# A change to a kernel

A Trainium2 kernel in Tile for eight cores. Each change is traced through the code before it is run; then its result is given, and at the end why.

## The inputs

From the reference program:

~~~python
kernel_name = 'mk_flamingo_gated_d1_seqx_r8_c8734d'
~~~

The reference program's inputs, by name, type and shape, before any split over the cores:

~~~text
x: bfloat16 [16, 128, 256]
ctx_2048: bfloat16 [16, 128, 256]
g_xattn: bfloat16 [1]
g_ffn: bfloat16 [1]
L0_xattn_theta_w: bfloat16 [64, 128]
L0_xattn_theta_b: bfloat16 [64]
L0_xattn_phi_w: bfloat16 [64, 128]
L0_xattn_phi_b: bfloat16 [64]
L0_xattn_g_w: bfloat16 [64, 128]
L0_xattn_g_b: bfloat16 [64]
L0_xattn_ln_gamma: bfloat16 [64, 256]
L0_xattn_ln_beta: bfloat16 [64, 256]
L0_xattn_out_w: bfloat16 [128, 64]
L0_xattn_out_b: bfloat16 [128]
L0_ffn_w_gate: bfloat16 [1024, 256]
L0_ffn_w_up: bfloat16 [1024, 256]
L0_ffn_w_down: bfloat16 [256, 1024]
~~~

## The kernel

This version passes the check below. Lines that stand in the diff are not repeated here, as marked.

~~~python
import concourse.tile as tile
from concourse import bass, mybir
from concourse.libnrt import PhysicalAddress, get_dma_mask_from_physical, logical_to_physical_core_id
from concourse.masks import make_identity
F32 = mybir.dt.float32
BF = mybir.dt.bfloat16
I16 = mybir.dt.int16
OP = mybir.AluOpType
ACT = mybir.ActivationFunctionType
AX = mybir.AxisListType
ET = mybir.EngineType
R = 8
ALL = [list(range(8))]
B2 = 2
EPS = 1e-5
def input_shard_spec():
    ax = ("core_a", "core_b", "hbm")
    return {
        "x": (ax, None, None),
        "ctx_2048": (ax, None, None),
        "L0_ffn_w_gate": (ax, None),
        "L0_ffn_w_up": (ax, None),
        "L0_ffn_w_down": (None, ax),
    }
def kernel(tc: tile.TileContext, ins: dict, outs: list) -> None:
    nc = tc.nc
# ... lines 27 to 32 stand in the diff
        tc.tile_pool(name="psB", bufs=1, space=bass.MemoryType.PSUM) as psB,
        tc.tile_pool(name="psX", bufs=1, space=bass.MemoryType.PSUM) as psX,
        tc.tile_pool(name="psG", bufs=4, space=bass.MemoryType.PSUM) as psG,
# ... lines 36 to 336 stand in the diff
                masks = [get_dma_mask_from_physical(phys(r), phys(0)) for r in range(R)]
                if rank == 0:
                    cc.wait_inc(recv, sum(bin(m).count("1") for m in masks[1:]), acquire=[every[:]])
                    continue
                pa0 = PhysicalAddress.from_phys(phys(0), node_id=arm.node_id_4)
                cc.remote_dma(every[:, b, rank, :], fin[:, b, :], remote_sem=recv, pid=pa0.pnc,
# ... lines 343 to 346 stand in the diff
~~~

## The check

Each version is built for the chip and then run in the instruction-level simulator with its race detector on. The run must end, and the outputs must be finite and agree with the reference within bounds. A version can fail by a data race, a semaphore race, a deadlock, NaN or inf, wrong values, a read of memory that it has not written, or a refusal by the build. The simulator fills memory that was never written with NaN and refuses most reads of bytes that still belong to an earlier tile. Tile gives a tile its slot at its first write; tiles of one tag take their slots in the order in which the code first writes them, while other ready work may be reordered; a deadlock over slots is found when the kernel is built.

## Change 1, to the kernel above

~~~diff
--- before.py
+++ after.py
@@ -27,6 +27,7 @@
     out = outs[0]
     V, S, G, T = nc.vector, nc.scalar, nc.gpsimd, nc.tensor
     row = lambda n: ins[n].rearrange("(o p) -> o p", o=1)
+    col = lambda n: ins[n].rearrange("(p o) -> p o", o=1)
     with (
         tc.tile_pool(name="sb", bufs=1) as sb,
         tc.tile_pool(name="psA", bufs=2, space=bass.MemoryType.PSUM) as psA,
@@ -36,301 +37,391 @@
     ):
         def t_(shape, dt, name):
             return sb.tile(shape, dt, name=name)
+        filed = []
+        def at(when, fn, *a, **k):
+            filed.append((when, len(filed), lambda: fn(*a, **k)))
+        P = {}
+        def psum(when, pool, tag, name, shape, dt=F32):
+            def make():
+                P[name] = pool.tile(shape, dt, tag=tag, name=name)
+            filed.append((when - 1e-4, len(filed), make))
+        def at_(when, fn):
+            filed.append((when, len(filed), fn))
         x_sb = t_([128, B2, 256], BF, "x_sb")
         ctx_sb = t_([128, B2, 256], BF, "ctx_sb")
         wtp = t_([128, 128], BF, "wtp")
-        wgu = t_([128, 2, 256], BF, "wgu")
-        wdn = t_([128, 2, 128], BF, "wdn")
+        wraw = t_([128, 3, 256], BF, "wraw")
         gw = t_([64, 128], BF, "gw")
         ow = t_([128, 64], BF, "ow")
         gam = t_([128, 256], BF, "gam")
         bet = t_([128, 256], BF, "bet")
-        brow = t_([1, 320], BF, "brow")
+        gbz = t_([128, 64], BF, "gbz")
+        bcol = t_([128, 3], BF, "bcol")
+        b3 = t_([128, 3], F32, "b3")
         gs = t_([128, 2], BF, "gs")
         ident = t_([128, 128], BF, "ident")
+        ones = t_([128, 128], BF, "ones")
+        avg = t_([128, 64], F32, "avg")
+        epst = t_([128, 1], F32, "epst")
+        k3 = {"a": t_([128, 3, 1], BF, "k3a"), "w": t_([128, 3, 1], BF, "k3w")}
+        nident, i24, ni24 = (t_([128, 128], BF, n) for n in ("nident", "i24", "ni24"))
+        g_sb = t_([128, B2, 2, 65], BF, "g_sb")
+        owT = t_([128, B2, 128], BF, "owT")
+        every = t_([128, B2, R, 256], BF, "every")
+        wT = t_([128, 768], BF, "wT")
+        wall = t_([128, R, 512], BF, "wall")
+        walld = t_([128, R, 256], BF, "walld")
+        wperm = t_([128, 768], BF, "wperm")
         make_identity(nc, ident[:])
         nc.sync.dma_start(x_sb[:], ins["x"].rearrange("b d t -> d b t"))
         nc.sync.dma_start(wtp[0:64, :], ins["L0_xattn_theta_w"][:, :])
         nc.sync.dma_start(wtp[64:128, :], ins["L0_xattn_phi_w"][:, :])
         nc.sync.dma_start(ctx_sb[:], ins["ctx_2048"].rearrange("b d t -> d b t"))
-        nc.sync.dma_start(wgu[:, 0, :], ins["L0_ffn_w_gate"][:, :])
-        nc.sync.dma_start(wgu[:, 1, :], ins["L0_ffn_w_up"][:, :])
-        nc.sync.dma_start(wdn[:], ins["L0_ffn_w_down"].rearrange("(c p) i -> p c i", p=128))
-        G.dma_start(brow[:, 0:64], row("L0_xattn_theta_b"))
-        G.dma_start(brow[:, 64:128], row("L0_xattn_phi_b"))
+        nc.sync.dma_start(wraw[:, 0, :], ins["L0_ffn_w_gate"][:, :])
+        nc.sync.dma_start(wraw[:, 1, :], ins["L0_ffn_w_up"][:, :])
+        nc.sync.dma_start(wraw[:, 2, :].rearrange("p (c i) -> p c i", c=2),
+                          ins["L0_ffn_w_down"].rearrange("(c p) i -> p c i", p=128))
+        V.memset(gbz[:], 0.0)
+        G.dma_start(bcol[0:64, 0:1], col("L0_xattn_theta_b"))
+        G.dma_start(bcol[0:64, 1:2], col("L0_xattn_phi_b"))
         G.dma_start(gw[:], ins["L0_xattn_g_w"][:, :])
-        G.dma_start(brow[:, 128:192], row("L0_xattn_g_b"))
         G.dma_start(gs[:, 0:1], ins["g_xattn"].rearrange("(p o) -> p o", o=1).to_broadcast([128, 1]))
         G.dma_start(gs[:, 1:2], ins["g_ffn"].rearrange("(p o) -> p o", o=1).to_broadcast([128, 1]))
+        G.dma_start(gbz[0:1, :], row("L0_xattn_g_b"))
         nc.sync.dma_start(ow[:], ins["L0_xattn_out_w"][:, :])
-        nc.sync.dma_start(brow[:, 192:320], row("L0_xattn_out_b"))
+        nc.sync.dma_start(bcol[:, 2:3], col("L0_xattn_out_b"))
         for h in range(2):
             nc.sync.dma_start(gam[64 * h:64 * h + 64, :], ins["L0_xattn_ln_gamma"][:, :])
             nc.sync.dma_start(bet[64 * h:64 * h + 64, :], ins["L0_xattn_ln_beta"][:, :])
         S.preload_act_table_set("natural_log_exp_and_others")
-        ones = t_([128, 512], BF, "ones")
         V.memset(ones[:], 1.0)
-        avg = t_([128, 64], F32, "avg")
         V.memset(avg[:], 1.0 / 128)
-        epst = t_([128, 1], F32, "epst")
         V.memset(epst[:], EPS)
-        k3 = {}
         for nm_, top in (("a", 1.875), ("w", 1.5)):
-            k3[nm_] = t_([128, 3, 1], BF, "k3" + nm_)
             for i, v in enumerate((0.25, top, -top)):
                 V.memset(k3[nm_][:, i, :], v)
-        g_sb = t_([128, B2, 2, 65], BF, "g_sb")
         V.memset(g_sb[:, :, :, 64:65], 1.0)
-        nident, i24, ni24 = (t_([128, 128], BF, n) for n in ("nident", "i24", "ni24"))
-        V.tensor_scalar(nident[:], ident[:], -1.0, None, OP.mult)
-        V.tensor_scalar(i24[:], ident[:], 24.0, None, OP.mult)
-        V.tensor_scalar(ni24[:], ident[:], -24.0, None, OP.mult)
-        every = t_([128, B2, R, 256], BF, "every")
-        def limits(u, nb, groups, kk, pre):
-            uf = u.rearrange("p (g j n) -> p g j n", g=groups, j=32)
-            shp = [128, groups, 32, nb]
-            c = t_(shp, BF, pre + "c")
-            t = t_(shp, BF, pre + "t")
-            m = t_([128, groups, 16, nb], BF, pre + "m")
-            lims = t_([128, 3, groups * nb], BF, pre + "lims")
-            V.tensor_scalar(c[:].bitcast(I16), uf.bitcast(I16), 0x7F80, None, OP.bitwise_and)
-            V.tensor_tensor(m[:], c[:, :, 0:16, :], c[:, :, 16:32, :], OP.max)
-            k = 8
-            while k >= 1:
-                V.tensor_tensor(m[:, :, 0:k, :], m[:, :, 0:k, :], m[:, :, k:2 * k, :], OP.max)
-                k //= 2
-            if groups == 1:
-                eb = m[:, 0, 0:1, :].to_broadcast([128, 3, nb])
-                V.tensor_tensor(lims[:], eb, k3[kk][:].to_broadcast([128, 3, nb]), OP.mult)
-            else:
-                eb = m[:, :, 0, :].unsqueeze(1).to_broadcast([128, 3, groups, nb])
-                V.tensor_tensor(lims[:].rearrange("p a (g n) -> p a g n", g=groups), eb,
-                                k3[kk][:].unsqueeze(3).to_broadcast([128, 3, groups, nb]), OP.mult)
-            lim = lambda i: lims[:, i, :].rearrange("p (g o n) -> p g o n", g=groups, o=1).to_broadcast(shp)
-            V.tensor_tensor(c[:], c[:], lim(0), OP.max)
-            V.tensor_tensor(t[:], uf, lim(1), OP.min)
-            V.tensor_tensor(t[:], t[:], lim(2), OP.max)
-            return t, c
-        flat = lambda a: a[:].rearrange("p g j n -> p (g j n)")
-        def quant(u, nb, groups, cmul, kk, pre):
-            t, c = limits(u, nb, groups, kk, pre)
-            V.tensor_scalar(c[:], c[:], cmul, None, OP.mult)
-            V.tensor_tensor(t[:], t[:], c[:], OP.add)
-            return flat(t), flat(c)
-        def qtrans(ps, tf, cf, k, j=None):
-            j = k if j is None else j
-            d = slice(k * 128, (k + 1) * 128)
-            e = slice(j * 128, (j + 1) * 128)
-            T.matmul(ps[:, d], tf[:, e], ident[:], start=True, stop=False)
-            T.matmul(ps[:, d], cf[:, e], nident[:], start=False, stop=True)
+        V.memset(owT[:], 0.0)
+        at(11.85, V.tensor_scalar, nident[:], ident[:], -1.0, None, OP.mult)
+        at(11.86, V.tensor_scalar, i24[:], ident[:], 24.0, None, OP.mult)
+        at(11.87, V.tensor_scalar, ni24[:], ident[:], -24.0, None, OP.mult)
+        class Quant:
+            def __init__(self, u, nb, groups, kk, pre):
+                self.nb, self.groups, self.kk = nb, groups, kk
+                self.uf = u.rearrange("p (g j n) -> p g j n", g=groups, j=32)
+                self.shp = [128, groups, 32, nb]
+                self.c = t_(self.shp, BF, pre + "c")
+                self.t = t_(self.shp, BF, pre + "t")
+                self.m = t_([128, groups, 16, nb], BF, pre + "m")
+                self.lims = t_([128, 3, groups * nb], BF, pre + "lims")
+                self.tf = self.t[:].rearrange("p g j n -> p (g j n)")
+                self.cf = self.c[:].rearrange("p g j n -> p (g j n)")
+            def lim(self, i):
+                return self.lims[:, i, :].rearrange("p (g o n) -> p g o n", g=self.groups, o=1).to_broadcast(self.shp)
+            def mask(self):
+                V.tensor_scalar(self.c[:].bitcast(I16), self.uf.bitcast(I16), 0x7F80, None, OP.bitwise_and)
+            def tree(self, k):
+                c, m = self.c, self.m
+                if k == 16:
+                    V.tensor_tensor(m[:], c[:, :, 0:16, :], c[:, :, 16:32, :], OP.max)
+                else:
+                    V.tensor_tensor(m[:, :, 0:k, :], m[:, :, 0:k, :], m[:, :, k:2 * k, :], OP.max)
+            def limits(self):
+                g, nb, k = self.groups, self.nb, k3[self.kk]
+                if g == 1:
+                    eb = self.m[:, 0, 0:1, :].to_broadcast([128, 3, nb])
+                    V.tensor_tensor(self.lims[:], eb, k[:].to_broadcast([128, 3, nb]), OP.mult)
+                else:
+                    eb = self.m[:, :, 0, :].unsqueeze(1).to_broadcast([128, 3, g, nb])
+                    V.tensor_tensor(self.lims[:].rearrange("p a (g n) -> p a g n", g=g), eb,
+                                    k[:].unsqueeze(3).to_broadcast([128, 3, g, nb]), OP.mult)
+            def cmax(self):
+                V.tensor_tensor(self.c[:], self.c[:], self.lim(0), OP.max)
+            def tmin(self):
+                V.tensor_tensor(self.t[:], self.uf, self.lim(1), OP.min)
+            def tmax(self):
+                V.tensor_tensor(self.t[:], self.t[:], self.lim(2), OP.max)
+            def cmul(self, f):
+                V.tensor_scalar(self.c[:], self.c[:], f, None, OP.mult)
+            def add(self):
+                V.tensor_tensor(self.t[:], self.t[:], self.c[:], OP.add)
+            def small(self, times):
+                at_(times[0], self.mask)
+                for k, w in zip((16, 8, 4, 2, 1), times[1:6]):
+                    at(w, self.tree, k)
+                at_(times[6], self.limits)
+        K4 = [slice(k * 128, (k + 1) * 128) for k in range(4)]
         st = t_([128, B2, 6], F32, "st")
         mv = t_([128, B2, 2], F32, "mv")
         rs = t_([128, B2], F32, "rs")
-        for b in range(B2):
-            V.bn_stats(st[:, b, :], x_sb[:, b, :])
-        for b in range(B2):
-            V.bn_aggr(mv[:, b, :], st[:, b, :])
-        S.activation(rs[:], mv[:, :, 1], ACT.Ln, bias=epst[:])
-        S.activation(rs[:], rs[:], ACT.Exp, scale=-0.5)
         xn = t_([128, B2, 256], BF, "xn")
         for b in range(B2):
-            V.tensor_scalar(xn[:, b, :], x_sb[:, b, :], mv[:, b, 0:1], rs[:, b:b + 1], OP.subtract, OP.mult)
-        aw = psA.tile([128, 512], BF, tag="A", name="aw")
-        T.transpose(aw[:, 0:128], wtp[:], ident[:])
-        T.transpose(aw[:, 128:192], gw[:], ident[0:64, 0:64])
+            at(11.0, V.bn_stats, st[:, b, :], x_sb[:, b, :])
+        for b in range(B2):
+            at(11.7, V.bn_aggr, mv[:, b, :], st[:, b, :])
+        at(12.0, S.activation, rs[:], mv[:, :, 1], ACT.Ln, bias=epst[:])
+        at(12.3, S.activation, rs[:], rs[:], ACT.Exp, scale=-0.5)
+        for b in range(B2):
+            at(12.5 + .1 * b, V.tensor_scalar, xn[:, b, :], x_sb[:, b, :], mv[:, b, 0:1], rs[:, b:b + 1],
+               OP.subtract, OP.mult)
+        at(12.8, V.tensor_copy, b3[0:64, 0:2], bcol[0:64, 0:2])
         wA = t_([128, 192], BF, "wA")
-        S.activation(wA[:, 0:128], aw[:, 0:128], ACT.Copy)
-        S.activation(wA[:, 128:192], aw[:, 128:192], ACT.Copy)
-        thp = psG.tile([64, 512], F32, tag="G", name="thp")
-        T.matmul(thp[:], wA[:, 0:64], ctx_sb[:].rearrange("p b t -> p (b t)"), start=True, stop=False)
-        T.matmul(thp[:], brow[:, 0:64], ones[0:1, :], start=False, stop=True)
+        psum(12.2, psA, "A", "aw", [128, 512], BF)
+        at_(12.2, lambda: T.transpose(P["aw"][:, 0:128], wtp[:], ident[:]))
+        at_(12.4, lambda: S.activation(wA[:, 0:128], P["aw"][:, 0:128], ACT.Copy))
         theta = t_([64, B2, 256], BF, "theta")
-        S.activation(theta[:].rearrange("p b t -> p (b t)"), thp[:], ACT.Copy)
-        php = psG.tile([64, B2, 256], F32, tag="G", name="php")
         phi = t_([64, B2, 256], BF, "phi")
-        gp = psA.tile([128, B2, 2, 64], F32, tag="A", name="gp")
-        for b in range(B2):
-            T.matmul(php[:, b, :], wA[:, 64:128], xn[:, b, :], start=True, stop=False)
-            T.matmul(php[:, b, :], brow[:, 64:128], ones[0:1, 0:256], start=False, stop=True)
-        S.activation(phi[:, 0, :], php[:, 0, :], ACT.Copy)
-        V.tensor_copy(phi[:, 1, :], php[:, 1, :])
-        for b in range(B2):
+        psum(12.65, psG, "G", "thp", [64, 512])
+        at_(12.65, lambda: T.matmul(P["thp"][:], wA[:, 0:64], ctx_sb[:].rearrange("p b t -> p (b t)"),
+                                    start=True, stop=True))
+        at_(13.2, lambda: S.activation(theta[:].rearrange("p b t -> p (b t)"), P["thp"][:], ACT.Identity,
+                                       bias=b3[0:64, 0:1]))
+        psum(13.15, psG, "G", "php", [64, B2, 256])
+        for b in range(B2):
+            at_(13.15 + .2 * b, lambda b=b: T.matmul(P["php"][:, b, :], wA[:, 64:128], xn[:, b, :],
+                                                     start=True, stop=True))
+        at_(13.45, lambda: V.tensor_scalar(phi[:, 0, :], P["php"][:, 0, :], b3[0:64, 1:2], None, OP.add))
+        at_(13.8, lambda: S.activation(phi[:, 1, :], P["php"][:, 1, :], ACT.Identity, bias=b3[0:64, 1:2]))
+        at_(13.6, lambda: T.transpose(P["aw"][:, 128:192], gw[:], ident[0:64, 0:64]))
+        at_(14.2, lambda: S.activation(wA[:, 128:192], P["aw"][:, 128:192], ACT.Copy))
+        for b in range(B2):
+            psum(14.0 + .4 * b, psG, "G", f"sc{b}", [128, 2, 256])
             for k in range(2):
-                T.matmul(gp[:, b, k, :], xn[:, b, k * 128:(k + 1) * 128], wA[:, 128:192], start=True, stop=False)
-                T.matmul(gp[:, b, k, :], ones[0:1, 0:128], brow[:, 128:192], start=False, stop=True)
-        S.activation(g_sb[:, :, :, 0:64], gp[:], ACT.Copy)
+                at_(14.0 + .4 * b, lambda b=b, k=k: T.matmul(P[f"sc{b}"][:, k, :], theta[:, b, k * 128:(k + 1) * 128],
+                                                             phi[:, b, :], start=True, stop=True))
+        psum(15.1, psA, "A", "gp", [128, B2, 2, 64])
+        def gproj(b, k):
+            T.matmul(P["gp"][:, b, k, :], xn[:, b, k * 128:(k + 1) * 128], wA[:, 128:192], start=True, stop=False)
+            T.matmul(P["gp"][:, b, k, :], ones[:], gbz[:], start=False, stop=True)
+        for b in range(B2):
+            for k in range(2):
+                at(15.1, gproj, b, k)
+        at_(15.45, lambda: S.activation(g_sb[:, :, :, 0:64], P["gp"][:], ACT.Copy))
         nm = t_([128, B2, 2], F32, "nm")
         dg = t_([128, B2, 2, 128], BF, "dg")
         pT = t_([128, B2, 2, 256], BF, "pT")
-        tx = psA.tile([128, B2, 2, 65], F32, tag="A", name="tx")
-        scs = []
-        for b in range(B2):
-            sc = psG.tile([128, 2, 256], F32, tag="G", name="sc")
-            for k in range(2):
-                T.matmul(sc[:, k, :], theta[:, b, k * 128:(k + 1) * 128], phi[:, b, :], start=True, stop=True)
-            scs.append(sc)
         rsum = t_([128, B2, 2, 1], F32, "rsum")
         txn = t_([128, B2, 2, 64], BF, "txn")
         st2 = t_([128, B2, 6], F32, "st2")
-        for b in range(B2):
-            V.tensor_reduce(nm[:, b, :], scs[b][:], AX.X, OP.max, negate=True)
-            V.tensor_scalar(dg[:, b, 0, :], ident[:], nm[:, b, 0:1], None, OP.mult)
-            S.activation(dg[:, b, 1, :], ident[:], ACT.Copy, scale=nm[:, b, 1:2])
-            sT = psG.tile([128, 2, 256], F32, tag="G", name="sT")
-            for k in range(2):
-                T.matmul(sT[:, k, :], phi[:, b, k * 128:(k + 1) * 128], theta[:, b, :], start=True, stop=False)
-                for m in range(2):
-                    T.matmul(sT[:, k, m * 128:(m + 1) * 128], ones[:, 0:128], dg[:, b, m, :],
-                             start=False, stop=(m == 1))
-            S.activation(pT[:, b], sT[:], ACT.Exp)
+        mv2 = t_([128, B2, 2], F32, "mv2")
+        def sbase(b, k):
+            T.matmul(P[f"sT{b}"][:, k, :], phi[:, b, k * 128:(k + 1) * 128], theta[:, b, :], start=True, stop=False)
+        def sdiag(b, k):
+            for m in range(2):
+                T.matmul(P[f"sT{b}"][:, k, m * 128:(m + 1) * 128], ones[:], dg[:, b, m, :],
+                         start=False, stop=(m == 1))
+        def txmm(b):
             for m in range(2):
                 for k in range(2):
-                    T.matmul(tx[:, b, m, :], pT[:, b, k, m * 128:(m + 1) * 128], g_sb[:, b, k, :],
+                    T.matmul(P["tx"][:, b, m, :], pT[:, b, k, m * 128:(m + 1) * 128], g_sb[:, b, k, :],
                              start=(k == 0), stop=(k == 1))
-        txs = psA.tile([128, 256], F32, tag="A", name="txs")
-        mv2 = t_([128, B2, 2], F32, "mv2")
-        av = psB.tile([128, 2], F32, tag="B", name="av")
-        for b in range(B2):
-            V.reciprocal(rsum[:, b], tx[:, b, :, 64:65])
-            V.tensor_tensor(txn[:, b], tx[:, b, :, 0:64], rsum[:, b].to_broadcast([128, 2, 64]), OP.mult)
-            V.bn_stats(st2[:, b, :], txn[:, b].rearrange("p m l -> p (m l)"))
-            V.bn_aggr(mv2[:, b, :], st2[:, b, :])
-            V.scalar_tensor_tensor(mv2[:, b, 1:2], mv2[:, b, 0:1], mv2[:, b, 0:1], mv2[:, b, 1:2], OP.mult, OP.add)
+        psum(16.55, psA, "A", "tx", [128, B2, 2, 65])
+        psum(17.3, psA, "A", "txs", [128, 256])
+        psum(18.0, psB, "B", "av", [128, 2])
+        for b, (o, o2) in enumerate(((0, 0), (.85, .8))):
+            at_(14.5 + .8 * b, lambda b=b: V.tensor_reduce(nm[:, b, :], P[f"sc{b}"][:], AX.X, OP.max, negate=True))
+            at_(15.2 + o, lambda b=b: V.tensor_scalar(dg[:, b, 0, :], ident[:], nm[:, b, 0:1], None, OP.mult))
+            at_(15.2 + o, lambda b=b: S.activation(dg[:, b, 1, :], ident[:], ACT.Copy, scale=nm[:, b, 1:2]))
+            psum(14.85 + .9 * b, psG, "G", f"sT{b}", [128, 2, 256])
+            at(14.85 + .9 * b, sbase, b, 0)
+            at(15.5 + o, sdiag, b, 0)
+            at(15.51 + o, sbase, b, 1)
+            at(15.52 + o, sdiag, b, 1)
+            at_(16.0 + o, lambda b=b: S.activation(pT[:, b], P[f"sT{b}"][:], ACT.Exp))
+            at(16.55 + o, txmm, b)
+            at_(16.95 + o, lambda b=b: V.reciprocal(rsum[:, b], P["tx"][:, b, :, 64:65]))
+            at_(16.96 + o, lambda b=b: V.tensor_tensor(txn[:, b], P["tx"][:, b, :, 0:64],
+                                                       rsum[:, b].to_broadcast([128, 2, 64]), OP.mult))
+            at_(17.3 + o, lambda b=b: V.bn_stats(st2[:, b, :], txn[:, b].rearrange("p m l -> p (m l)")))
+            at_(17.6 + o2, lambda b=b: V.bn_aggr(mv2[:, b, :], st2[:, b, :]))
+            at_(17.8 + o2, lambda b=b: V.scalar_tensor_tensor(mv2[:, b, 1:2], mv2[:, b, 0:1], mv2[:, b, 0:1],
+                                                              mv2[:, b, 1:2], OP.mult, OP.add))
             for m in range(2):
-                T.matmul(txs[64 * b:64 * b + 64, m * 128:(m + 1) * 128], txn[:, b, m, :], ident[:],
-                         start=True, stop=True)
-            T.matmul(av[64 * b:64 * b + 64, :], avg[:], mv2[:, b, :], start=True, stop=True)
+                at_(17.35 + o, lambda b=b, m=m: T.matmul(P["txs"][64 * b:64 * b + 64, m * 128:(m + 1) * 128],
+                                                         txn[:, b, m, :], ident[:], start=True, stop=True))
+            at_(18.05 + o, lambda b=b: T.matmul(P["av"][64 * b:64 * b + 64, :], avg[:], mv2[:, b, :],
+                                                start=True, stop=True))
         avs = t_([128, 2], F32, "avs")
-        V.tensor_copy(avs[:], av[:])
         nvr = t_([128, 1], F32, "nvr")
-        V.scalar_tensor_tensor(nvr[:], avs[:, 0:1], avs[:, 0:1], avs[:, 1:2], OP.mult, OP.subtract)
         r2 = t_([128, 1], F32, "r2")
-        S.activation(r2[:], nvr[:], ACT.Ln, bias=epst[:], scale=-1.0)
-        S.activation(r2[:], r2[:], ACT.Exp, scale=-0.5)
         h1 = t_([128, 256], F32, "h1")
         h2 = t_([128, 256], BF, "h2")
-        V.scalar_tensor_tensor(h1[:], txs[:], avs[:, 0:1], gam[:], OP.subtract, OP.mult)
-        V.scalar_tensor_tensor(h2[:], h1[:], r2[:], bet[:], OP.mult, OP.add)
-        V.tensor_scalar(h2[:], h2[:], 0.0, None, OP.max)
+        at_(19.3, lambda: V.tensor_copy(avs[:], P["av"][:]))
+        at(19.4, V.scalar_tensor_tensor, nvr[:], avs[:, 0:1], avs[:, 0:1], avs[:, 1:2], OP.mult, OP.subtract)
+        at(19.7, S.activation, r2[:], nvr[:], ACT.Ln, bias=epst[:], scale=-1.0)
+        at(19.95, S.activation, r2[:], r2[:], ACT.Exp, scale=-0.5)
+        at_(19.6, lambda: V.scalar_tensor_tensor(h1[:], P["txs"][:], avs[:, 0:1], gam[:], OP.subtract, OP.mult))
+        at(20.3, V.scalar_tensor_tensor, h2[:], h1[:], r2[:], bet[:], OP.mult, OP.add)
+        at(20.8, V.tensor_scalar, h2[:], h2[:], 0.0, None, OP.max)
         th = t_([128, 2], F32, "th")
-        S.activation(th[:], gs[:], ACT.Exp, scale=2.0)
-        G.tensor_scalar(th[:], th[:], 1.0, None, OP.add)
-        V.reciprocal(th[:], th[:])
-        G.tensor_scalar(th[:], th[:], -2.0, 1.0, OP.mult, OP.add)
         thh = t_([128, 1], BF, "thh")
         thl = t_([128, 1], F32, "thl")
         thI = t_([128, 2, 128], BF, "thI")
-        tob = t_([1, 128], BF, "tob")
-        owT = t_([128, B2, 128], BF, "owT")
-        V.memset(owT[:], 0.0)
-        G.tensor_copy(thh[:], th[:, 0:1])
-        G.tensor_tensor(thl[:], th[:, 0:1], thh[:], OP.subtract)
-        G.tensor_scalar(thI[:, 0, :], ident[:], th[:, 0:1], None, OP.mult)
-        G.tensor_scalar(thI[:, 1, :], ident[:], thl[:], None, OP.mult)
-        G.tensor_scalar(tob[:], brow[:, 192:320], th[0:1, 0:1], None, OP.mult)
-        owp = psB.tile([128, 128], BF, tag="B", name="owp")
+        tob = t_([128, 1], F32, "tob")
+        at(15.0, S.activation, th[:], gs[:], ACT.Exp, scale=2.0)
+        at(15.1, G.tensor_scalar, th[:], th[:], 1.0, None, OP.add)
+        at(15.95, V.reciprocal, th[:], th[:])
+        at(16.2, G.tensor_scalar, th[:], th[:], -2.0, 1.0, OP.mult, OP.add)
+        at(16.3, G.tensor_copy, thh[:], th[:, 0:1])
+        at(16.4, G.tensor_tensor, thl[:], th[:, 0:1], thh[:], OP.subtract)
+        at(16.5, G.tensor_scalar, thI[:, 0, :], ident[:], th[:, 0:1], None, OP.mult)
+        at(16.6, G.tensor_scalar, thI[:, 1, :], ident[:], thl[:], None, OP.mult)
+        at(16.7, G.tensor_tensor, tob[:], th[:, 0:1], bcol[:, 2:3], OP.mult)
+        psum(17.1, psB, "B", "owp", [128, 128], BF)
         for h in range(2):
-            T.transpose(owp[64 * h:64 * h + 64, :], ow[:], ident[:])
+            at_(17.1, lambda h=h: T.transpose(P["owp"][64 * h:64 * h + 64, :], ow[:], ident[:]))
         for b in range(B2):
             o_ = slice(64 * b, 64 * b + 64)
-            S.activation(owT[o_, b, :], owp[o_, :], ACT.Copy, scale=th[o_, 0:1])
-        x1 = psX.tile([128, B2, 256], F32, tag="X", name="x1")
-        for b in range(B2):
-            T.matmul(x1[:, b, :], ident[:], x_sb[:, b, :], start=True, stop=False)
+            at_(17.5, lambda b=b, o_=o_: S.activation(owT[o_, b, :], P["owp"][o_, :], ACT.Copy, scale=th[o_, 0:1]))
+        for b in range(B2):
+            o = (18.5, 19.45)[b]
+            psum(o, (psX, psB)[b], "XB"[b], f"x1{b}", [128, 256])
+            at_(o, lambda b=b: T.matmul(P[f"x1{b}"][:], ident[:], x_sb[:, b, :], start=True, stop=False))
             for i in range(2):
-                T.matmul(x1[:, b, :], thI[:, i, :], ctx_sb[:, b, :], start=False, stop=False)
-            T.matmul(x1[:, b, :], tob[:], ones[0:1, 0:256], start=False, stop=False)
-            T.matmul(x1[:, b, :], owT[:, b, :], h2[:], start=False, stop=True)
-        wT = t_([128, 768], BF, "wT")
-        wall = t_([128, R, 512], BF, "wall")
-        walld = t_([128, R, 256], BF, "walld")
-        wperm = t_([128, 768], BF, "wperm")
-        G.tensor_copy(wperm[:, 0:512].rearrange("p (m j n) -> p m j n", m=2, j=32),
-                      wgu[:].rearrange("p m (n j) -> p m j n", j=32))
-        G.tensor_copy(wperm[:, 512:768].rearrange("p (m j n) -> p m j n", m=2, j=32),
-                      wdn[:].rearrange("p m (n j) -> p m j n", j=32))
-        G.memset(every[:].rearrange("p b r t -> p (b r t)").bitcast(F32), 0.0)
-        tg_, cg_ = quant(wperm[:, 0:512], 8, 2, 96.0, "w", "wg")
-        td_, cd_ = quant(wperm[:, 512:768], 4, 2, 96.0, "w", "wd")
-        ps = psA.tile([128, 512], F32, tag="A", name="wps")
+                at_(o, lambda b=b, i=i: T.matmul(P[f"x1{b}"][:], thI[:, i, :], ctx_sb[:, b, :],
+                                                 start=False, stop=False))
+            at_(21.0, lambda b=b: T.matmul(P[f"x1{b}"][:], owT[:, b, :], h2[:], start=False, stop=True))
+        at(13.2, G.tensor_copy, wperm[:, 0:512].rearrange("p (m j n) -> p m j n", m=2, j=32),
+           wraw[:, 0:2, :].rearrange("p m (n j) -> p m j n", j=32))
+        at(14.2, G.tensor_copy, wperm[:, 512:768].rearrange("p (j n c) -> p c j n", j=32, c=2),
+           wraw[:, 2, :].rearrange("p (c n j) -> p c j n", j=32, c=2))
+        at(17.0, G.memset, every[:].rearrange("p b r t -> p (b r t)").bitcast(F32), 0.0)
+        wq = Quant(wperm[:], 8, 3, "w", "wq")
+        wq.small((15.15, 15.9, 16.2, 16.3, 16.4, 16.5, 16.6))
+        at_(17.1, wq.cmax)
+        at(17.9, wq.cmul, 96.0)
+        at_(17.35, wq.tmin)
+        at_(18.7, wq.tmax)
+        at_(19.2, wq.add)
+        psum(19.9, psG, "G", "wps", [128, 512])
+        psum(20.6, psG, "G", "wps2", [128, 512])
+        down = lambda a, c: a[:, 512:768].rearrange("p (x c) -> p c x", c=2)[:, c]
+        def wtrans(ps, k, ta, ca):
+            T.matmul(P[ps][:, K4[k]], ta, ident[:], start=True, stop=False)
+            T.matmul(P[ps][:, K4[k]], ca, nident[:], start=False, stop=True)
         for k in range(4):
-            qtrans(ps, tg_, cg_, k)
-        S.activation(wT[:, 0:512].rearrange("p (m j n) -> p m j n", m=4, j=32),
-                     ps[:].rearrange("p (m n j) -> p m j n", m=4, j=32), ACT.Copy)
-        ps = psB.tile([128, 512], F32, tag="B", name="wps2")
+            at(19.9, wtrans, "wps", k, wq.tf[:, K4[k]], wq.cf[:, K4[k]])
         for k in range(2):
-            qtrans(ps, td_, cd_, k)
-        S.activation(wT[:, 512:768], ps[:, 0:256], ACT.Copy)
-        cctx = tc.collective(replica_groups=ALL, shared_outs=[wall[:], walld[:], every[:]], sems=4)
-        cc = cctx.__enter__()
-        sg, sd, sf0, sf1 = cc.sems
-        ig = cc.remote_dma_broadcast_einops(wall[:], wT[:, 0:512], remote_sem=sg, repeat="R p f -> S p R f")
-        id_ = cc.remote_dma_broadcast_einops(walld[:], wT[:, 512:768], remote_sem=sd, repeat="R p f -> S p R f")
-        cc.wait_inc(sg, ig, acquire=[wall[:]])
-        cc.wait_inc(sd, id_, acquire=[walld[:]])
+            at(20.6, wtrans, "wps2", k, down(wq.tf, k), down(wq.cf, k))
+        at_(20.6, lambda: S.activation(wT[:, 0:512].rearrange("p (m j n) -> p m j n", m=4, j=32),
+                                       P["wps"][:].rearrange("p (m n j) -> p m j n", m=4, j=32), ACT.Copy))
+        at_(21.0, lambda: S.activation(wT[:, 512:768], P["wps2"][:, 0:256], ACT.Copy))
+        C = {}
+        def share():
+            C["ctx"] = tc.collective(replica_groups=ALL, shared_outs=[wall[:], walld[:], every[:]], sems=4)
+            cc = C["cc"] = C["ctx"].__enter__()
+            sg, sd = cc.sems[0:2]
+            ig = cc.remote_dma_broadcast_einops(wall[:], wT[:, 0:512], remote_sem=sg, repeat="R p f -> S p R f")
+            id_ = cc.remote_dma_broadcast_einops(walld[:], wT[:, 512:768], remote_sem=sd, repeat="R p f -> S p R f")
+            cc.wait_inc(sg, ig, acquire=[wall[:]])
+            cc.wait_inc(sd, id_, acquire=[walld[:]])
+        at_(21.4, share)
         fin = t_([128, B2, 256], BF, "fin")
+        x1d = t_([128, B2, 256], F32, "x1d")
         st3 = t_([128, B2, 6], F32, "st3")
         mv3 = t_([128, B2, 2], F32, "mv3")
         r3 = t_([128, B2], F32, "r3")
-        for b in range(B2):
-            V.bn_stats(st3[:, b, :], x1[:, b, :])
-            V.bn_aggr(mv3[:, b, :], st3[:, b, :])
-            S.activation(r3[:, b:b + 1], mv3[:, b, 1:2], ACT.Ln, bias=epst[:])
-            S.activation(r3[:, b:b + 1], r3[:, b:b + 1], ACT.Exp, scale=-0.5)
+        nmr = t_([128, 1], F32, "nmr")
+        for b in range(B2):
+            at_(21.4, lambda b=b: V.bn_stats(st3[:, b, :], P[f"x1{b}"][:]))
+            at(21.7 + .2 * b, V.bn_aggr, mv3[:, b, :], st3[:, b, :])
+            at(21.9 + .2 * b, S.activation, r3[:, b:b + 1], mv3[:, b, 1:2], ACT.Ln, bias=epst[:])
+            at(21.95 + .2 * b, S.activation, r3[:, b:b + 1], r3[:, b:b + 1], ACT.Exp, scale=-0.5)
+        xq = [t_([128, 256], BF, f"xq{b}") for b in range(B2)]
+        pj = lambda a: a.rearrange("p (j n) -> p j n", j=32)
+        pn = lambda a: a.rearrange("p (n j) -> p j n", j=32)
+        at_(22.4, lambda: V.tensor_scalar(pj(xq[0][:]), pn(P["x10"][:]), mv3[:, 0, 0:1], r3[:, 0:1],
+                                          OP.subtract, OP.mult))
+        at(22.35, V.scalar_tensor_tensor, nmr[:], mv3[:, 1, 0:1], -1.0, r3[:, 1:2], OP.mult, OP.mult)
+        at_(22.6, lambda: S.activation(pj(xq[1][:]), pn(P["x11"][:]), ACT.Identity, bias=nmr[:],
+                                       scale=r3[:, 1:2]))
         junk = t_([128, 1], F32, "junk")
-        S.activation(junk[:], r3[:, 1:2], ACT.Silu)
-        xqTs = []
-        for b in range(B2):
-            n = f"b{b}"
-            xq = t_([128, 256], BF, n + "xq")
-            V.tensor_scalar(xq[:].rearrange("p (j n) -> p j n", j=32), x1[:, b, :].rearrange("p (n j) -> p j n", j=32),
-                            mv3[:, b, 0:1], r3[:, b:b + 1], OP.subtract, OP.mult)
-            tf, cf = quant(xq[:], 8, 1, 24.0, "a", n + "q")
-            qT = psA.tile([128, 256], F32, tag="A", name="qT")
+        at(22.8, S.activation, junk[:], r3[:, 1:2], ACT.Silu)
+        for b in range(B2):
+            at_(23.0, lambda b=b: S.activation(x1d[:, b, :], P[f"x1{b}"][:], ACT.Identity, bias=tob[:]))
+        xqT = [t_([128, 256], BF, f"xqT{b}") for b in range(B2)]
+        qx = [Quant(xq[b][:], 8, 1, "a", f"q{b}") for b in range(B2)]
+        for b, q in enumerate(qx):
+            q.small([22.9 + .25 * i + .4 * b for i in range(7)])
+            o = 24.65 + b
+            at_(o, q.cmax)
+            at_(o + .1, q.tmin)
+            at(o + .3, q.cmul, 24.0)
+            at_(o + .4, q.tmax)
+            at_(o + .5, q.add)
+            o = 25.5 + .9 * b
+            psum(o, psA, "A", f"qT{b}", [128, 256])
             for k in range(2):
-                qtrans(qT, tf, cf, k)
-            xqT = t_([128, 256], BF, n + "xqT")
-            S.activation(xqT[:], qT[:], ACT.Copy)
-            xqTs.append(xqT)
-        dn = psB.tile([128, B2, 256], F32, tag="B", name="dn")
-        for b in range(B2):
-            xqT = xqTs[b]
-            for hh in range(2):
-                n = f"b{b}h{hh}"
-                gg = psG.tile([128, 512], F32, tag="G", name="gg")
-                uu = psG.tile([128, 512], F32, tag="G", name="uu")
-                for (dst, off) in ((gg, 0), (uu, 256)):
-                    for k in range(2):
-                        T.matmul(dst[:], xqT[:, k * 128:(k + 1) * 128],
-                                 wall[:, hh * 4:(hh + 1) * 4, off + k * 128:off + (k + 1) * 128],
-                                 start=(k == 0), stop=(k == 1))
-                sl_ = t_([128, 512], BF, n + "sl")
-                up_ = t_([128, 512], BF, n + "up")
-                u_ = t_([128, 512], BF, n + "u")
-                S.activation(sl_[:], gg[:], ACT.Silu)
-                S.activation(up_[:], uu[:], ACT.Copy)
-                V.tensor_tensor(u_[:], sl_[:], up_[:], OP.mult)
-                t, c = limits(u_[:], 4, 4, "a", n + "i")
-                tf, cf = flat(t), flat(c)
-                cT = psA.tile([128, 512], F32, tag="A", name="cT")
-                tT = psA.tile([128, 512], F32, tag="A", name="tT")
-                cs, ts = t_([128, 512], BF, n + "cs"), t_([128, 512], BF, n + "ts")
-                ks = [slice(k * 128, (k + 1) * 128) for k in range(4)]
-                for d in ks:
-                    T.matmul(cT[:, d], cf[:, d], ni24[:], start=True, stop=True)
-                for d in ks:
-                    T.matmul(tT[:, d], cf[:, d], i24[:], start=True, stop=False)
-                    T.matmul(tT[:, d], tf[:, d], ident[:], start=False, stop=True)
-                S.activation(cs[:], cT[:], ACT.Copy)
-                S.activation(ts[:], tT[:], ACT.Copy)
-                for i, src in enumerate((cs, ts)):
-                    for k, d in enumerate(ks):
-                        T.matmul(dn[:, b, :], src[:, d], walld[:, hh * 4 + k, :],
-                                 start=(hh == 0 and i == 0 and k == 0), stop=(hh == 1 and i == 1 and k == 3))
-            d1 = t_([128, 256], F32, f"d1{b}")
-            S.activation(d1[:], dn[:, b, :], ACT.Copy, scale=th[:, 1:2])
-            V.tensor_tensor(fin[:, b, :], d1[:], x1[:, b, :], OP.add)
-            recv = (sf0, sf1)[b]
+                at(o, wtrans, f"qT{b}", k, q.tf[:, K4[k]], q.cf[:, K4[k]])
+            at_(o + .4, lambda b=b: S.activation(xqT[b][:], P[f"qT{b}"][:], ACT.Copy))
+        dnames = ("gg", "uu")
+        sl = [t_([128, 512], BF, f"sl{i}") for i in range(4)]
+        up = [t_([128, 512], BF, f"up{i}") for i in range(4)]
+        uA, uB, uC = t_([128, 512], BF, "uA"), t_([128, 1024], BF, "uB"), t_([128, 512], BF, "uC")
+        ud = [uA[:], uB[:, 0:512], uB[:, 512:1024], uC[:]]
+        def gate_up(i, which):
+            b, hh = divmod(i, 2)
+            for k in range(2):
+                T.matmul(P[f"{dnames[which]}{i}"][:], xqT[b][:, k * 128:(k + 1) * 128],
+                         wall[:, hh * 4:(hh + 1) * 4, which * 256 + k * 128:which * 256 + (k + 1) * 128],
+                         start=(k == 0), stop=(k == 1))
+        tg = (26.2, 27.9, 29.6, 31.3)
+        tm = (28.2, 30.0, 31.2, 32.6)
+        for i in range(4):
+            for w in range(2):
+                psum(tg[i] + .85 * w, psG, "G", f"{dnames[w]}{i}", [128, 512])
+                at(tg[i] + .85 * w, gate_up, i, w)
+            at_(tg[i] + 1.0, lambda i=i: S.activation(sl[i][:], P[f"gg{i}"][:], ACT.Silu))
+            at_(tg[i] + 1.8, lambda i=i: S.activation(up[i][:], P[f"uu{i}"][:], ACT.Copy))
+            at(tm[i], V.tensor_tensor, ud[i], sl[i][:], up[i][:], OP.mult)
+        QA, QB, QC = Quant(uA[:], 4, 4, "a", "iA"), Quant(uB[:], 4, 8, "a", "iB"), Quant(uC[:], 4, 4, "a", "iC")
+        QA.small((28.5, 28.7, 28.9, 29.1, 29.3, 29.5, 29.7))
+        at_(29.9, QA.cmax)
+        at_(30.2, QA.tmin)
+        at_(30.6, QA.tmax)
+        QB.small((31.6, 31.9, 32.3, 32.7, 32.9, 33.1, 33.3))
+        at_(33.5, QB.cmax)
+        at_(34.1, QB.tmin)
+        at_(34.7, QB.tmax)
+        QC.small((32.8, 33.0, 33.2, 33.4, 33.6, 34.2, 34.8))
+        at_(35.3, QC.cmax)
+        at_(35.6, QC.tmin)
+        at_(35.9, QC.tmax)
+        psum(30.5, psB, "B", "dn0", [128, 256])
+        psum(30.5, psX, "X", "dn1", [128, 256])
+        cs = [t_([128, 512], BF, f"cs{i}") for i in range(4)]
+        ts = [t_([128, 512], BF, f"ts{i}") for i in range(4)]
+        src = [(QA, 0), (QB, 0), (QB, 512), (QC, 0)]
+        def ctrans(i):
+            q, o = src[i]
+            for d in K4:
+                T.matmul(P[f"cT{i}"][:, d], q.cf[:, o + d.start:o + d.stop], ni24[:], start=True, stop=True)
+        def ttrans(i):
+            q, o = src[i]
+            for d in K4:
+                e = slice(o + d.start, o + d.stop)
+                T.matmul(P[f"tT{i}"][:, d], q.cf[:, e], i24[:], start=True, stop=False)
+                T.matmul(P[f"tT{i}"][:, d], q.tf[:, e], ident[:], start=False, stop=True)
+        def dmm(i, s_, last):
+            b, hh = divmod(i, 2)
+            for k, d in enumerate(K4):
+                T.matmul(P[f"dn{b}"][:], s_[i][:, d], walld[:, hh * 4 + k, :],
+                         start=(hh == 0 and not last and k == 0), stop=(hh == 1 and last and k == 3))
+        tc_ = (30.4, 34.0, 34.5, 35.7)
+        tt_ = (31.0, 35.2, 35.7, 36.3)
+        for i in range(4):
+            psum(tc_[i], psA, "A", f"cT{i}", [128, 512])
+            at(tc_[i], ctrans, i)
+            at_(tc_[i] + .45, lambda i=i: S.activation(cs[i][:], P[f"cT{i}"][:], ACT.Copy))
+            psum(tt_[i], psA, "A", f"tT{i}", [128, 512])
+            at(tt_[i], ttrans, i)
+            at_(tt_[i] + .45, lambda i=i: S.activation(ts[i][:], P[f"tT{i}"][:], ACT.Copy))
+            at(tt_[i] + .5, dmm, i, cs, False)
+            at(tt_[i] + .95, dmm, i, ts, True)
+        def finish(b):
+            V.scalar_tensor_tensor(fin[:, b, :], P[f"dn{b}"][:], th[:, 1:2], x1d[:, b, :], OP.mult, OP.add)
+            cc = C["cc"]
+            recv = cc.sems[2 + b]
             for arm in tc.SwitchCoreId([ET.Pool], n=128):
                 rank = arm.logical % R
                 phys = lambda r: logical_to_physical_core_id(arm.logical - rank + r, arm.node_id_4)
@@ -343,4 +434,10 @@
                               routing_id=pa0.rid, dma_engine_mask=masks[rank])
             nc.sync.dma_start(out[b:b + 1, :, :].rearrange("n o t -> o n t"), fin[:, b:b + 1, :])
             nc.sync.dma_start(out[b + 2:16:2, :, :].rearrange("n o t -> o n t"), every[:, b, 1:R, :])
-        cctx.__exit__(None, None, None)
+        at(37.1, finish, 0)
+        at(37.7, finish, 1)
+        filed.sort(key=lambda f: f[:2])
+        with tc.manual_schedule(engines={ET.PE, ET.DVE, ET.Activation, ET.Pool}):
+            for _, _, fn in filed:
+                fn()
+        C["ctx"].__exit__(None, None, None)
~~~

### Trace

1. The hunks, in order.
 - `col` lambda added.
 - Setup: `at`, `at_` and `psum` file closures under a time. `wgu`/`wdn` become `wraw`, `brow` becomes `bcol`/`gbz`/`b3`, and `ones` shrinks to [128,128].
 - `limits`/`quant` become class `Quant` with separate steps.
 - Attention: the same arithmetic, filed. Theta and phi biases go through ACT/DVE operands and the g bias through `ones`×`gbz`. `x1` splits into `x10` (pool psX) and `x11` (psB).
 - Weights: one `Quant` of 3 groups over `wperm`, and `share` for the collective.
 - FFN: `sl`, `up`, `uA/uB/uC`, `QA/QB/QC`, PSUM tags G, A, B, X, and tables `tg`, `tm`, `tc_`, `tt_`.
 - `finish` for both batches, then `filed.sort(key=lambda f: f[:2])`, with the closures run inside `tc.manual_schedule`.

2. What fixes program order? Each entry is `(when, len(filed), fn)`, the list is sorted by the first two fields, and `for _, _, fn in filed: fn()` runs them. An instruction therefore comes into being at its `when`; its place in the source only breaks ties. Every producer must come before its consumer in this order, and the tables must be checked by number.

3. Setup operands. `gbz` is memset to 0 and then row 0 gets the bias by DMA. `ones[:]` as lhsT [128,128] with `gbz` [128,64] gives the bias in every output row. `bcol[0:64,0:2]` is written by two DMAs, and `b3[0:64,0:2]` is copied at 12.8, before theta reads it at 13.2 and phi at 13.45. `tob` is F32 [128,1], made at 16.7 from `th` (16.2) and `bcol[:,2:3]`. All these operands are in SBUF, so the GpSimd instructions touch no PSUM. Closed.

4. Is the out bias lost from `x1`? The old `tob` matmul added one constant per partition over all t. The new statistics omit it, but `bn_stats` runs over t for each partition, so subtracting the mean removes such a constant. The residual gets it back through `x1d = Identity(x1 + tob)` at 23.0. Closed by the bias in `x1d`.

5. The permutation of down weights. Destination `(j n c)` with n=4, c=2 puts element (c,n,j) at 8j+2n+c. Source `(c n j)` also has 2·4·32 = 256 elements. Group 3 of `Quant(wperm[:], 8, 3, ...)` sees nb=8 as (n,c), so each block is 32 values of j, as before. `down` takes stride 2 from offset c and yields x = 4j+n, the former column order. Times: copy 14.2, mask 15.15, tree 15.9 to 16.5, limits 16.6, cmax 17.1, tmin 17.35, cmul 17.9, tmax 18.7, add 19.2, transposes 19.9 and 20.6, `wT` 20.6 and 21.0, share 21.4. In order.

6. Attention order. xn 12.5/12.6; php 13.15/13.35; phi 13.45/13.8; sc0 14.0, sc1 14.4; nm 14.5/15.3; dg 15.2/16.05; sdiag 15.5/16.35; pT 16.0/16.85; g_sb 15.45; txmm 16.55/17.4; rsum 16.95/17.8; mv2 17.8/18.6; av 18.05/18.9; avs 19.3; h2 20.3/20.8; last x1 matmul 21.0. Could `sbase(b,1)` with `start=True` clear the first half's bits, as the Trainium skill's PSUM page says a first matmul clears the whole bank? It is filed at 15.51, after `sdiag(b,0)` at 15.5 has finished columns 0:256. No later matmul adds there, and only bits are cleared. Closed.

7. PSUM slots. There are 2+1+1+4 = 8 banks.
 - Tag G: thp, php, sc0, sc1 take four slots. sT0 (14.85) follows thp's read at 13.2, and sT1 (15.75) php's at 13.8. wps 19.9 and wps2 20.6 follow sc0 (14.5) and sc1 (15.3). gg0 to uu1 follow sT0, sT1, wps, wps2 (last read 21.0). gg2 at 29.6 follows gg0 (27.2), uu2 at 30.45 follows uu0 (28.0), gg3 at 31.3 follows gg1 (28.9), uu3 at 32.15 follows uu1 (29.7).
 - Tag B: owp is read at 17.5, av at 19.3, x11 begins at 19.45 and is last read at 23.0, then dn0 at 31.5. Tag X: x10, then dn1 at 36.2.
 - Tag A late: cT0 30.4, tT0 31.0, cT1 34.0, cT2 34.5, tT1 35.2 (cT1 read 34.45), tT2 35.7 (cT2 read 34.95), cT3 35.7 (tT1 read 35.65), tT3 36.3 (tT2 read 36.15).
 No slot cycle here.

8. The x path. r3 ends at 22.15, nmr 22.35, xq0 22.4, xq1 22.6. Quant b=0 runs 22.9 to 25.15, qT0 25.5, xqT0 25.9, gg0 26.2. Batch 1: add 26.15, qT1 26.4, xqT1 26.8, first used at 29.6. In order.

9. The gate/up products. The lines are `at_(tg[i] + 1.0, ... sl[i] ...)`, `at_(tg[i] + 1.8, ... up[i] ...)` and `at(tm[i], V.tensor_tensor, ud[i], sl[i][:], up[i][:], OP.mult)`, with `tg = (26.2, 27.9, 29.6, 31.3)` and `tm = (28.2, 30.0, 31.2, 32.6)`. Does every product follow its `up`?
 - i=0: sl 27.2, up 28.0, product 28.2. Good.
 - i=1: sl 28.9, up 29.7, product 30.0. Good.
 - i=2: sl 30.6, up 29.6+1.8 = 31.4, product 31.2. The product comes first.
 - i=3: sl 32.3, up 33.1, product 32.6. The product comes first again.

10. Can anything else supply `up[2]` before 31.2? `up = [t_([128, 512], BF, f"up{i}") for i in range(4)]` makes a separate named tile for each i, and its only writer is the ACT copy at `tg[i] + 1.8`. No memset covers it. Could dependency tracking turn the pair round? Tracking follows the sequence in which instructions are created. With the read created first, the later copy is a write after a read and is ordered behind it. The sorted list creates the DVE product at 31.2 and the ACT copy at 31.4, so the read finds a tile with no write behind it and, since a slot comes at first write, no slot of its own. This is a fault on every schedule.

11. The remaining places. QB.mask at 31.6 and QC.mask at 32.8 follow their products (31.2 and 32.6), so they carry the bad data on. QA: tmax 30.6 before tT0 31.0. QB: cmax 33.5 before 34.0, tmax 34.7 before 35.2. QC: cmax 35.3 before 35.7, tmax 35.9 before 36.3. The dn0 chain is 31.5, 31.95, 35.7, 36.15, read at 37.1. The dn1 chain is 36.2, 36.65, 36.8, 37.25, read at 37.7. These close.

12. Weighing. Slots, operands and the other time tables close. The certain fault is `V.tensor_tensor` for i=2 reading `up[2]` at 31.2 before its only write at 31.4, repeated for i=3 at 32.6 against 33.1. A NaN downstream would only be the consequence if the read were let through. The forecast is a failure as a read of memory never written.

Verdict before the run: it reads memory that it has not written, or goes out of bounds (chance of passing: 4 in 100).

### Result

The version read memory that it had not written, or went out of bounds.

~~~text
concourse.bass_interp.WorkerFailure: Worker process crashed during simulation: 1 (exit code 1), 2 (exit code 1), 3 (exit code 1), 4 (exit code 1), 5 (exit code 1), 6 (exit code 1), 7 (exit code 1), 8 (exit code 1)
Worker 1 raised RuntimeError: Attempt to read data for sbuf tensor up2_226 (id: 87) accessed memory that's uninitialized
(The other workers' errors are in this exception's `raised`, and on stderr.)
~~~

## Why change 1 failed

Another version passed the same check. Against the failing version:

~~~diff
--- before.py
+++ after.py
@@ -366,7 +366,7 @@
                          wall[:, hh * 4:(hh + 1) * 4, which * 256 + k * 128:which * 256 + (k + 1) * 128],
                          start=(k == 0), stop=(k == 1))
         tg = (26.2, 27.9, 29.6, 31.3)
-        tm = (28.2, 30.0, 31.2, 32.6)
+        tm = (28.2, 30.0, 31.5, 33.2)
         for i in range(4):
             for w in range(2):
                 psum(tg[i] + .85 * w, psG, "G", f"{dnames[w]}{i}", [128, 512])
@@ -383,7 +383,7 @@
         at_(33.5, QB.cmax)
         at_(34.1, QB.tmin)
         at_(34.7, QB.tmax)
-        QC.small((32.8, 33.0, 33.2, 33.4, 33.6, 34.2, 34.8))
+        QC.small((33.25, 33.35, 33.55, 33.65, 34.15, 34.2, 34.8))
         at_(35.3, QC.cmax)
         at_(35.6, QC.tmin)
         at_(35.9, QC.tmax)
~~~

The sorted list fixes creation order: `filed.sort(key=lambda f: f[:2])`, then `for _, _, fn in filed: fn()`. `up[i]` has one writer, the ACT copy filed at `tg[i] + 1.8`. Its reader, `V.tensor_tensor, ud[i], sl[i][:], up[i][:]`, is filed at `tm[i]`.

For i=2 the copy is at 29.6+1.8 = 31.4 and the read at 31.2. For i=3 they are at 33.1 and 32.6. The reads are therefore created first. By the language, dependencies follow accesses already recorded, so the later copy can only be held behind the read, never supply it. The message names `up2_226`, the i=2 operand. The same fault at i=3 is not run.

In the repair, `tm = (28.2, 30.0, 31.5, 33.2)` puts both products after their copies (31.5 > 31.4, 33.2 > 33.1). The second hunk is needed with it: `QC.small` began at 32.8, which would precede the new product at 33.2, so `QC.mask` would read `uC` unwritten. It now starts at 33.25. `QB.mask` at 31.6 already follows 31.5. This cures the order rather than hiding it.

A chip would be harmed too: the product would use whatever bytes lay in `up[2]`, because the code has no earlier write. The deciding order comes from the code and the rule on dependencies from the language; the message confirms the read of `up[2]` before any write.

The trace in hindsight. The deciding step is 9, which sets the two tables side by side; step 10 closes it by showing a single writer per `up` tile. Recounted, 31.4 against 31.2 and 33.1 against 32.6 hold, as do the PSUM slot walk in step 7 and the tables in steps 5, 6, 8 and 11. One clause of step 10, "no slot of its own", is a guess: the message reports a read of sbuf tensor `up2_226` as uninitialized, and says nothing of a missing slot. The result settles that the read is let through the build and caught in simulation. The second fault, i=3 at 32.6, is absent from the passing version, which files it at 33.2.

To carry over. When instructions are filed under hand-written times and replayed in sorted order, compare each consumer's time with its producer's, trip by trip. After moving one time, recheck the next reader, as `QC.mask` shows here.
